# A change to a kernel

A Trainium2 kernel in raw Bass for eight cores. Each change is traced through the code before it is run; then its result is given, and at the end why.

## The inputs

From the reference program:

~~~python
kernel_name = 'mk_recurrent_d1_jaxref_2048_e0c6b1'
~~~

The reference program's inputs, by name, type and shape, before any split over the cores:

~~~text
L0_attn_feat_patch: float32 [8, 2048, 2048]
L0_attn_ln_w: float32 [2048]
L0_attn_ln_b: float32 [2048]
L0_attn_in_proj_W: float32 [96, 2048]
L0_attn_conv_w: float32 [96, 1, 3]
L0_attn_conv_b: float32 [96]
L0_attn_x_proj_W: float32 [38, 96]
L0_attn_dt_proj_W: float32 [96, 6]
L0_attn_dt_proj_b: float32 [96]
L0_attn_A_log: float32 [96, 16]
L0_attn_D_param: float32 [96]
L0_attn_out_proj_W: float32 [2048, 96]
L0_ffn_w1: float32 [5632, 2048]
L0_ffn_w2: float32 [2048, 5632]
L0_ffn_w3: float32 [5632, 2048]
~~~

## The kernel

This version passes the check below. Parts that the changes do not touch are left out, as marked.

~~~python
import numpy as np
from contextlib import ExitStack
import concourse.bass as bass
import concourse.mybir as mybir
from concourse.bass_utils import run_bass_kernel_spmd
F32 = mybir.dt.float32
BF16 = mybir.dt.bfloat16
I16 = mybir.dt.int16
F8 = mybir.dt.float8e4
AF = mybir.ActivationFunctionType
ALU = mybir.AluOpType
AXX = mybir.AxisListType.X
L = 2048
C = 2048
H = 5632
D = 96
NST = 16
RK = 6
EPS = 1e-5
NT = L // 128
NCC = C // 128
HB = 512
NHB = H // HB
NK2 = H // 128
EARLY = 5
WN = float(H * C)
NX = 5
NSTG = 4
HP = H // 4
HL = L // 2
NB = 6
NG = 8
UNITS = [("a", hb, t) for hb in range(EARLY) for t in range(NT)]
# ... lines 34 to 38 left out
U3 = len(UNITS)
for _hb in range(EARLY, NHB):
    for _t in range(NT):
        UNITS += [("a", _hb, _t), ("b", _hb, _t)]
NU = len(UNITS)
UI = {u: i for i, u in enumerate(UNITS)}
AORD = {u: i for i, u in enumerate([x for x in UNITS if x[0] == "a"])}
BORD = {u: i for i, u in enumerate([x for x in UNITS if x[0] == "b"])}
UB = [x for x in UNITS if x[0] == "b"]
NEARLY = EARLY * NT
REP = 8
def gslot_a(j):
    return j if j < NEARLY else NEARLY + j
def gslot_b(k):
    return NEARLY + k
def nstore(g):
    return g // NG if g < NEARLY else g // NG - 1
def nload(g):
    return (g - NEARLY) // NG
WBLK = [("1", hb) for hb in range(EARLY)] + [("3", hb) for hb in W3EARLY]
for _hb in range(EARLY, NHB):
    WBLK += [("1", _hb), ("3", _hb)]
WIDX = {b: i for i, b in enumerate(WBLK)}
def units_of(b):
    return [UI[("a" if b[0] == "1" else "b", b[1], t)] for t in range(NT)]
FIRST_U = {min(units_of(b)): b for b in WBLK}
END_U = {b: max(units_of(b)) for b in WBLK}
PRO = [[] for _ in range(NT)]
AFTER = [[] for _ in range(NU)]
PIECES = []
def _put(where, piece):
    PIECES.append(piece)
    where.append(len(PIECES) - 1)
_m1 = [("m", "1", b, q) for b in range(1, NHB) for q in range(4)]
for _t in range(1, NT - 1):
    for _ in range((_t * 33) // 14 - ((_t - 1) * 33) // 14):
        _put(PRO[_t], _m1.pop(0))
TAIL = []
# ... lines 77 to 90 left out
    elif _u in _pick:
# ... lines 92 to 103 left out
for _hb in range(EARLY, NHB):
    _q = [("q", m, _hb + 1, q) for m in "13" for q in range(4)] if _hb + 1 < NHB else []
    for _t in range(NT):
        _w = AFTER[UI[("b", _hb, _t)]]
        if _q and _t in (0, 1, 3, 4, 6, 7, 9, 10):
# ... lines 109 to 114 left out
            _n = 1 if _t >= 1 and len(_q2) > (30 if _hb == NHB - 3 else 15) else 0
            for _ in range(_n):
                _put(_w, _q2.pop(0))
        elif 1 <= _t <= 8:
            for _ in range(2):
                if _q2:
                    _put(_w, _q2.pop(0))
# ... lines 122 to 125 left out
NP = len(PIECES)
PASS_DONE = {}
QORD = {}
MPASS = {}
_n = 0
for _t in range(NT):
# ... lines 132 to 138 left out
VSUM = {p: i for i, p in enumerate(p for p in TAIL if PIECES[p][0] == "v")}
# ... lines 140 to 160 left out
PASS_END = _n
NQ = len(QORD)
QPIECE = {PIECES[p][1:]: p for p in QORD}
N_AT = 12
N_WQ = 2
N_SP = 17
QX_DIR = list(range(N_AT + N_SP, NK2))
QX_SPL = list(range(N_AT + N_WQ, N_AT + N_SP))
SPILL = list(range(N_AT, N_AT + N_SP))
SPILL_P = {QPIECE[("2", k, 0)]: k for k in SPILL}
SPILL_SLOT = {s: [p for p in SPILL_P if p % NSTG == s] for s in range(NSTG)}
def qx_home(k):
    if k in QX_DIR:
        i = k - QX_DIR[0]
        return i // 2, i % 2
    i = len(QX_DIR) + k - QX_SPL[0]
    return i // 2, i % 2
U_SPL, U_DU, U_BC0 = 20, 26, 34
U_SC0, SCD = 84, 5
SCAN_AT = {U_SC0 + SCD * s: s for s in range(2 * NST)}
EXP_AT = {}
# ... lines 182 to 186 left out
def build_core_program():
    nc = bass.Bass("TRN2", target_bir_lowering=False)
    dr = {}
    def din(name, shp, dt=F32, kind="ExternalInput"):
        dr[name] = nc.dram_tensor(name, list(shp), dt, kind=kind).ap()
# ... lines 192 to 207 left out
    din("h_scr", (L, H), kind="Internal")
    din("a_scr", (EARLY, NT, 128, HB), kind="Internal")
    din("w2q_scr", (NK2, 128, C), F8, kind="Internal")
    din("bc_scr", (REP, 2 * NST + 1, L), kind="Internal")
    wsrc = {"1": dr["w1B"], "3": dr["w3B"]}
    es = ExitStack()
    SB = lambda n, shp, dt=F32: es.enter_context(nc.sbuf_tensor(n, list(shp), dt))
    SEM = lambda n: es.enter_context(nc.semaphore(n))
    qx = SB("qx", (128, NT * C), BF16)
    wq = SB("wq", (128, 4 * 8192), F8)
    stg = SB("stg", (128, NSTG * 2048))
    i16 = SB("i16", (128, 2 * 2048), I16)
    sh = SB("sh", (128, 6 * HB))
    yb = SB("yb", (D, L))
    at = SB("at", (128, 46 * 256))
# ... lines 223 to 236 left out
    hsd = SB("hsd", (128, NT))
# ... lines 238 to 248 left out
    WS = {"1": 0, "3": 1, "2": 2}
# ... lines 250 to 255 left out
    def mcol(p):
        kind, m, b, q = PIECES[p]
        i = MC0[m] + (b if m == "2" else 4 * b + q)
        return mtmp[:, i:i + 1]
# ... lines 260 to 275 left out
    wqf = wq[:].bitcast(F32)
    zT = lambda t: wqf[:, (t % 4) * 2048:(t % 4 + 1) * 2048].rearrange(
        "p (a b) -> p a b", b=128)
    qb = lambda t: sh[:, (t % 3) * 1024:(t % 3 + 1) * 1024].bitcast(I16)
    qbb = lambda t: sh[:, (t % 3) * 1024:(t % 3 + 1) * 1024].bitcast(BF16)
    stg_s = lambda p: stg[:, (p % NSTG) * 2048:(p % NSTG + 1) * 2048]
    stg8 = lambda p: stg_s(p)[:, 0:512].bitcast(F8)
    i16_s = lambda n: i16[:, (n % 2) * 2048:(n % 2 + 1) * 2048]
    wq_s = lambda b: wq[:, (WIDX[b] % 4) * 8192:(WIDX[b] % 4 + 1) * 8192]
    KB = 256
    gs = lambda g: (sh[:, (g % NG) * HB:(g % NG + 1) * HB] if g % NG < 6
                    else (at[:, 44 * KB:46 * KB], sh2[:])[g % NG - 6])
# ... lines 288 to 293 left out
    half = lambda s: slice((s % 2) * HL, (s % 2 + 1) * HL)
    bcd_sb = at[0:2 * NST + RK, 8 * KB:16 * KB]
    ucv = at[0:D, 32 * KB:40 * KB]
    at8 = at[:].bitcast(F8)
    at2 = at[:].bitcast(BF16)
    wq2 = wq[:].bitcast(BF16)
    HT = [at2[:, 0:NK2 * 128], wq2[:, 8192:8192 + NK2 * 128]]
    outproj_sb = at[0:D, 11 * KB:19 * KB]
    qx8 = qx[:].bitcast(F8)
    def w2c(k):
        if k < N_AT:
            return at8[:, 19 * 1024 + k * 2048:19 * 1024 + (k + 1) * 2048]
        if k < N_AT + N_WQ:
            i = k - N_AT
            return wq[:, 27 * 1024 + i * 2048:27 * 1024 + (i + 1) * 2048]
        s, i = qx_home(k)
        return qx8[:, s * 4096 + i * 2048:s * 4096 + (i + 1) * 2048]
    xo = lambda t: wqf[:, (t % 2) * 2048:(t % 2 + 1) * 2048]
    gg = lambda v: sh[:, (v % 3) * HB:(v % 3 + 1) * HB]
    rr = lambda v: sh[:, (3 + v % 3) * HB:(4 + v % 3) * HB]
    ps = [es.enter_context(nc.psum_tensor(f"ps{i}", [128, 512], F32)) for i in range(8)]
    bank = lambda i: ps[i % NB]
    s_cst = SEM("s_cst")
    s_xf = [SEM(f"s_xf{i}") for i in range(NX)]
    s_x = [SEM(f"s_x{i}") for i in range(NX)]
    s_stg = [SEM(f"s_stg{i}") for i in range(NSTG)]
# ... lines 320 to 333 left out
    s_pc = SEM("s_pc")
# ... lines 335 to 337 left out
    s_thr = SEM("s_thr")
    s_q2 = SEM("s_q2")
    s_w2s = [SEM(f"s_w2s{i}") for i in range(NSTG)]
    s_mm = SEM("s_mm")
# ... lines 342 to 344 left out
    s_gs = [SEM(f"s_gs{i}") for i in range(NG)]
# ... lines 346 to 359 left out
    s_ya = SEM("s_ya")
    s_hc = SEM("s_hc")
    s_ht = [SEM(f"s_ht{i}") for i in range(2)]
    s_op = SEM("s_op")
    s_w2l = SEM("s_w2l")
    s_mf = SEM("s_mf")
    s_po = SEM("s_po")
    s_g = SEM("s_g")
    s_ev = SEM("s_ev")
    s_xo = [SEM(f"s_xo{i}") for i in range(2)]
    s_o = [SEM(f"s_o{i}") for i in range(2)]
    NCST = 10
    def bank_wait(eng, i):
        k = i - NB
        if k < 0:
            return
        if k >= NU:
            eng.wait_ge(s_g, k - NU + 1)
        elif UNITS[k][0] == "a":
            eng.wait_ge(s_ea, AORD[UNITS[k]] + 1)
        else:
            eng.wait_ge(s_eb, BORD[UNITS[k]] + 1)
    blk_ctx = nc.Block("main")
    blk = blk_ctx.__enter__()
    @blk.sync
    def _(sy):
        def first_x(t):
            sy.dma_start(out=xt(t), in_=dr["x"][t * 128:(t + 1) * 128, :]
                         ).then_inc(s_xf[t], 16)
        for t in range(NX):
            first_x(t)
        def slot_wait(o):
            if o in VSUM:
                sy.wait_ge(s_vs, VSUM[o] + 1)
            elif o in SPILL_P:
                sy.wait_ge(s_w2s[o % NSTG], 16 * (SPILL_SLOT[o % NSTG].index(o) + 1))
            elif o < NP:
                sy.wait_ge(s_pc, PASS_DONE[o])
            else:
                sy.wait_ge(s_pc, PASS_END + (o - NP) + 1)
        def load_piece(p):
            kind, m, b, q = PIECES[p]
            if p >= NSTG:
                slot_wait(p - NSTG)
            src = dr["w2T"][b] if m == "2" else wsrc[m][b, q]
            sy.dma_start(out=stg_s(p), in_=src).then_inc(s_stg[p % NSTG], 16)
        def load_h(t, j):
            n = 4 * t + j
            p = NP + n
            slot_wait(p - NSTG)
            if j == 0:
                g = gslot_b(BORD[("b", NHB - 1, t)])
                sy.wait_ge(s_gs[g % NG], 16 * (nstore(g) + 1))
            sy.dma_start(out=stg_s(p)[:, 0:HP],
                         in_=dr["h_scr"][t * 128:(t + 1) * 128, j * HP:(j + 1) * HP]
                         ).then_inc(s_stg[p % NSTG], 16)
        def turn_h(t, j):
            n = 4 * t + j
            sy.wait_ge(s_q2, NQ + n + 1)
            if t >= 2 and j == 0:
                sy.wait_ge(s_mf, 4 * (t - 2) + 4)
            sy.dma_start_transpose(
                out=HT[t % 2][:, j * HP:(j + 1) * HP]
                .rearrange("p (a b) -> p a b", b=128),
                in_=i16_s(NQ + n)[:, 0:HP].bitcast(BF16)
            ).then_inc(s_ht[n % 2], 16)
        def load_x(t):
            if t >= 2:
                sy.wait_ge(s_o[t % 2], 64 * (t // 2))
            sy.dma_start(out=xo(t), in_=dr["x"][t * 128:(t + 1) * 128, :]
                         ).then_inc(s_xo[t % 2], 16)
        for t in range(NT):
            for p in PRO[t]:
                load_piece(p)
            if t == 0:
                sy.dma_start(out=inproj_sb, in_=dr["inprojT"][:]).then_inc(s_cst, 16)
                for src, dst in (("lnw", lnw_sb), ("lnb", lnb_sb),
                                 ("Alog", A_sb[:]), ("Dp", Dp_c),
# ... lines 438 to 443 left out
        for u in range(NU):
            for p in AFTER[u]:
                load_piece(p)
            kind, hb, t = UNITS[u]
            if u == U3 + 112:
                sy.wait_ge(s_ya, 2 * NST)
                sy.dma_start(out=outproj_sb, in_=dr["outprojT"][:]).then_inc(s_op, 16)
            if kind == "b" and hb == NHB - 1 and t >= 8:
                if t == 8:
                    for j in range(4):
                        load_h(0, j)
                if t >= 9:
                    turn_h((t - 9) // 4, (t - 9) % 4)
                if 9 <= t <= 12:
                    load_h(1, t - 9)
        turn_h(1, 3)
        sy.wait_ge(s_mm, NU)
        load_x(0)
        for j in range(4):
            load_h(2, j)
        for t in range(NT):
            if t + 1 < NT:
                load_x(t + 1)
            if t >= 1 and t + 1 < NT:
                for j in range(4):
                    turn_h(t + 1, j)
                    if t + 2 < NT:
                        load_h(t + 2, j)
        for i in range(2):
            sy.wait_ge(s_o[i], 64 * (NT // 2))
    @blk.gpsimd
    def _(g):
# ... lines 476 to 493 left out
        def load_bc(s):
            n = s // 2
            if s == 0:
                g.wait_ge(s_bcs, 16 * REP)
                g.wait_ge(s_du, 1)
            if s >= 2:
                g.wait_ge(s_yp, s - 1)
                g.wait_ge(s_ya, s - 1)
            g.dma_start(out=Bn(s), in_=dr["bc_scr"][:, n:n + 1, half(s)]
                        .to_broadcast([REP, D // REP, HL])).then_inc(s_bl[s % 2], 16)
            g.dma_start(out=Cn(s), in_=dr["bc_scr"][:, NST + n:NST + n + 1, half(s)]
                        .to_broadcast([REP, D // REP, HL])).then_inc(s_cl[s % 2], 16)
        def add_y(s):
            g.wait_ge(s_yp, s + 1)
            g.tensor_tensor(yb[:, half(s)], yb[:, half(s)], Cn(s), ALU.add
                            ).then_inc(s_ya, 1)
        for u in range(NU):
# ... lines 511 to 530 left out
            if u >= 2:
                for p in AFTER[u - 2]:
                    if p in SPILL_P:
                        g.wait_ge(s_q2, QORD[p] + 1)
                        g.dma_start(out=dr["w2q_scr"][SPILL_P[p]], in_=stg8(p)
                                    ).then_inc(s_w2s[p % NSTG], 16)
            if kind == "b" and hb == NHB - 1 and t == 0:
                for i in range(NSTG):
                    g.wait_ge(s_w2s[i], 16 * len(SPILL_SLOT[i]))
                for k in range(N_AT, N_AT + N_WQ):
                    g.dma_start(out=w2c(k), in_=dr["w2q_scr"][k]).then_inc(s_w2l, 16)
            if kind == "b" and hb == NHB - 1:
                g.wait_ge(s_mm, u + 1)
                for k in QX_SPL:
                    if qx_home(k)[0] == t:
                        g.dma_start(out=w2c(k), in_=dr["w2q_scr"][k]
                                    ).then_inc(s_w2l, 16)
        for v in range(4 * NT):
            t, cb = v // 4, v % 4
            g.wait_ge(s_ev, v + 1)
            g.dma_start(out=dr["out"][t * 128:(t + 1) * 128, cb * 512:(cb + 1) * 512],
                        in_=xo(t)[:, cb * 512:(cb + 1) * 512]).then_inc(s_o[t % 2], 16)
    @blk.tensor
    def _(pe):
        def in_proj(t):
            g, o = t // 4, (t % 4) * 128
            pe.wait_ge(s_fold, 1)
            if t % 4 == 0 and g >= 2:
                pe.wait_ge(s_ipe, g - 1)
            pe.wait_ge(s_zev, 4 * t + 4)
            for c in range(NCC):
                ins = pe.matmul(ps[6 + g % 2][0:D, o:o + 128],
                                inproj_sb[:, c * D:(c + 1) * D], zT(t)[:, c, :],
                                start=(c == 0), stop=(c == NCC - 1))
            ins.then_inc(s_ip, 1)
        def turn_q(t):
            pe.wait_ge(s_qb, t + 1)
            for b in range(2):
                if t >= 1:
                    pe.wait_ge(s_qev, 2 * (t - 1) + b + 1)
                bk = ps[4 + b][:].bitcast(BF16)
                for c in range(8):
                    ins = pe.transpose(bk[:, c * 128:(c + 1) * 128],
                                       qbb(t)[:, (8 * b + c) * 128:(8 * b + c + 1) * 128],
                                       identb)
                ins.then_inc(s_qt, 1)
# ... lines 577 to 601 left out
        def mean_total(i, m, b):
            pe.wait_ge(s_msum, i)
            pe.matmul(ps[b][:, 0:1], onesm[:], wcol(m), start=True, stop=True
                      ).then_inc(s_mtot, 1)
        def delta_in(j):
            pe.matmul(ps[4 + j][0:D, :], dtT_sb[2 * NST:2 * NST + RK, :],
                      bcd_sb[2 * NST:2 * NST + RK, j * 512:(j + 1) * 512],
                      start=True, stop=True).then_inc(s_pj, 1)
# ... lines 610 to 632 left out
        for u in range(NB, NU):
# ... lines 634 to 636 left out
            for c in range(NCC):
                if u in FIRST_U and c % 4 == 0:
                    pe.wait_ge(s_q2, QORD[QPIECE[(m, hb, c // 4)]] + 1)
                ins = pe.matmul(bank(u)[:], qx[:, t * C + c * 128:t * C + (c + 1) * 128],
                                wq_s((m, hb))[:, c * HB:(c + 1) * HB],
                                start=(c == 0), stop=(c == NCC - 1))
            ins.then_inc(s_mm, 1)
            if u == U_FIN3:
                mean_total(2, "3", 6)
            if u == U_TOT2:
                mean_total(3, "2", 6)
        pe.wait_ge(s_op, 16)
        pe.wait_ge(s_ya, 2 * NST)
        for v in range(4 * NT):
            t, cb = v // 4, v % 4
            cols = slice(cb * 512, (cb + 1) * 512)
            if v >= 2:
                pe.wait_ge(s_ev, v - 1)
            else:
                pe.wait_ge(s_thr, 3)
            pe.matmul(ps[6 + v % 2][:], yb[:, t * 128:(t + 1) * 128], outproj_sb[:, cols],
                      start=True, stop=True).then_inc(s_po, 1)
            bank_wait(pe, NU + v)
            if cb == 0:
                for i in range(2):
                    pe.wait_ge(s_ht[i], 16 * (2 * t + 2))
            if v == 0:
                pe.wait_ge(s_q2, NQ)
                pe.wait_ge(s_w2l, 16 * N_SP)
            for k in range(NK2):
                ins = pe.matmul(bank(NU + v)[:], HT[t % 2][:, k * 128:(k + 1) * 128],
                                w2c(k)[:, cols], start=(k == 0), stop=(k == NK2 - 1))
            ins.then_inc(s_mf, 1)
    @blk.vector
    def _(v):
        def x_stats(t):
            b6 = bst[:, (t % 2) * 24:(t % 2 + 1) * 24]
            if t < NX:
                v.wait_ge(s_xf[t], 16)
            else:
                v.wait_ge(s_x[t % NX], 16 * (t // NX))
            for i in range(4):
                v.bn_stats(b6[:, 6 * i:6 * i + 6], xt(t)[:, i * 512:(i + 1) * 512])
            v.drain()
            v.bn_aggr(mv[:, 2 * t:2 * t + 2], b6).then_inc(s_st, 1)
# ... lines 682 to 704 left out
        def ip_out(g):
            v.wait_ge(s_ip, 4 * g + 4)
            v.tensor_single_scalar(xin[:, g * 512:(g + 1) * 512], ps[6 + g % 2][0:D, :],
                                   bvec_c, ALU.add).then_inc(s_ipe, 1)
# ... lines 709 to 723 left out
        def mean_sum(m):
            v.drain()
            v.wait_ge(s_pc, MPASS[m])
            v.tensor_reduce(wcol(m), mtmp[:, MC0[m]:MC1[m]], AXX, ALU.add
                            ).then_inc(s_msum, 1)
        def mean_scale(i, m):
            v.wait_ge(s_mtot, i)
            v.tensor_scalar(winv(m), ps[3 if m == "1" else 6][:, 0:1], 1.0 / WN, EPS, ALU.mult, ALU.max)
            v.drain()
            if m == "2":
                v.tensor_single_scalar(w2h_c, winv(m), 1.0 / 127.0, ALU.mult)
            else:
                v.tensor_single_scalar((sx1 if m == "1" else sx3)[:], sxi[:], winv(m),
                                       ALU.mult)
            v.reciprocal(wscale(m), winv(m))
            v.drain()
            v.tensor_copy(th[:, 10:11], wscale(m)).then_inc(s_thr, 1)
        def dual_sum(p):
            v.wait_ge(s_stg[p % NSTG], 16 * (p // NSTG + 1))
            src = stg_s(p)[:, 0:1024] if p == D1[-1] else stg_s(p)
            v.tensor_reduce(mcol(p), src, AXX, ALU.add, apply_absolute_value=True)
        def clip_piece(p):
# ... lines 746 to 748 left out
            if m == "2":
                dst = stg8(p) if p in SPILL_P else w2c(b)
                if b == 0:
                    v.wait_ge(s_ya, 2 * NST)
                if b in QX_DIR:
                    v.wait_ge(s_mm, UI[("b", NHB - 1, qx_home(b)[0])] + 1)
            else:
                dst = wq_s((m, b))[:, q * 2048:(q + 1) * 2048]
                i = WIDX[(m, b)]
# ... lines 758 to 763 left out
        def h_scale(t):
            c1 = slice(t, t + 1)
            mx = hst[:, t:t + 1]
            v.drain()
            v.tensor_reduce(mx, hmx[:, t * NHB:(t + 1) * NHB], AXX, ALU.max)
            v.drain()
            v.tensor_scalar(mx, mx, sx3[:, c1], EPS, ALU.mult, ALU.max)
            v.drain()
            v.reciprocal(hst[:, NT + t:NT + t + 1], mx)
            v.tensor_single_scalar(hsd[:, c1], mx, w2h_c, ALU.mult)
            v.drain()
            v.tensor_scalar(hsq[:, c1], hst[:, NT + t:NT + t + 1], sx3[:, c1], 127.0,
                            ALU.mult, ALU.mult).then_inc(s_hc, 1)
        def h_cast(n):
            v.wait_ge(s_pc, PASS_END + n + 1)
            pc = i16_s(NQ + n)[:, 0:HP]
            v.tensor_copy(pc.bitcast(BF16), pc).then_inc(s_q2, 1)
        def tail_sum(p):
            v.wait_ge(s_stg[p % NSTG], 16 * (p // NSTG + 1))
            v.tensor_reduce(mcol(p), stg_s(p), AXX, ALU.add, apply_absolute_value=True
                            ).then_inc(s_vs, 1)
        def bcd_out(j):
            v.wait_ge(s_pj, j + 1)
            v.tensor_copy(bcd_sb[:, j * 512:(j + 1) * 512], ps[j][0:2 * NST + RK, :]
                          ).then_inc(s_pje, 1)
        def delta_out(j):
            v.wait_ge(s_pj, 4 + j + 1)
            v.tensor_single_scalar(spt[:, j * 512:(j + 1) * 512], ps[4 + j][0:D, :],
                                   dtb_c, ALU.add).then_inc(s_pje, 1)
# ... lines 793 to 822 left out
        for u in range(NU):
            kind, hb, t = UNITS[u]
            if kind == "b":
# ... lines 826 to 836 left out
                v.tensor_reduce(hmx[:, t * NHB + hb:t * NHB + hb + 1], gs(g), AXX, ALU.max,
                                apply_absolute_value=True).then_inc(s_hm, 1)
                if hb == NHB - 1:
                    h_scale(t)
                    if t >= 10:
                        h_cast(t - 10)
            if u >= 2:
                for p in AFTER[u - 2]:
                    if PIECES[p][0] == "q":
# ... lines 846 to 876 left out
                    v.tensor_copy(carry_c, Bn(s)[:, HL - 1:HL])
                v.wait_ge(s_cl[s % 2], 16 * (s // 2 + 1))
                v.tensor_tensor(Cn(s), Bn(s), Cn(s), ALU.mult).then_inc(s_yp, 1)
        for n in (6, 7):
            h_cast(n)
        for w in range(4 * NT):
            t, cb = w // 4, w % 4
            c1 = slice(t, t + 1)
            cols = slice(cb * 512, (cb + 1) * 512)
            if cb == 0:
                v.wait_ge(s_xo[t % 2], 16 * (t // 2 + 1))
            if w == 0:
                for i in range(NG):
                    v.wait_ge(s_gs[i], 16 * (len(range(i, NEARLY + NT * NHB, NG)) - 1))
            v.tensor_scalar(rr(w), xo(t)[:, cols], mv[:, 2 * t:2 * t + 1], r1c(t),
                            ALU.subtract, ALU.mult)
            v.wait_ge(s_po, w + 1)
            v.drain()
            v.tensor_tensor(rr(w), ps[6 + w % 2][:], rr(w), ALU.add)
            v.drain()
            v.wait_ge(s_g, w + 1)
            v.tensor_tensor(rr(w), rr(w), gg(w), ALU.mult)
            v.drain()
            v.tensor_tensor(xo(t)[:, cols], rr(w), xo(t)[:, cols], ALU.add).then_inc(s_ev, 1)
            if 1 <= t < NT - 1 and cb in (0, 1):
                for j in (2 * cb, 2 * cb + 1):
                    h_cast(4 * (t + 1) + j)
    @blk.scalar
    def _(sc):
        sc.preload_act_table_set("sqrt_and_others")
        sc.wait_ge(s_gset, 1)
        def x_roots(t):
            va = mv[:, 2 * t + 1:2 * t + 2]
            sc.wait_ge(s_st, t + 1)
            sc.activation(stds[:, 2 * t:2 * t + 1], va, AF.Sqrt, bias=eps_c)
            sc.activation(stds[:, 2 * t + 1:2 * t + 2], va, AF.Sqrt, scale=1.0 + EPS,
                          bias=eps2_c).then_inc(s_sq, 1)
        def z_out(t):
            for b in range(4):
                sc.wait_ge(s_zt, 4 * t + b + 1)
                if t >= 4 and b == 0:
                    sc.wait_ge(s_ip, t - 3)
                sc.activation(zT(t)[:, 4 * b:4 * b + 4, :],
                              ps[b][:].rearrange("p (a b) -> p a b", b=128), AF.Copy
                              ).then_inc(s_zev, 1)
        def q_out(t):
            for b in range(2):
                sc.wait_ge(s_qt, 2 * t + b + 1)
                sc.activation(qx[:, t * C + b * 1024:t * C + (b + 1) * 1024],
                              ps[4 + b][:].bitcast(BF16), AF.Copy).then_inc(s_qev, 1)
        def sum_piece(p):
            sc.wait_ge(s_stg[p % NSTG], 16 * (p // NSTG + 1))
            sc.activation(stg_s(p), stg_s(p), AF.Abs, accum_out=mcol(p)).then_inc(s_pc, 1)
        def scale_piece(p):
            n = QORD[p]
            sc.wait_ge(s_stg[p % NSTG], 16 * (p // NSTG + 1))
            if n >= 2:
                sc.wait_ge(s_q2, n - 1)
            sc.activation(i16_s(n), stg_s(p), AF.Copy, scale=wscale(PIECES[p][1])
                          ).then_inc(s_pc, 1)
        def h_piece(n):
            t = n // 4
            p = NP + n
            sc.wait_ge(s_stg[p % NSTG], 16 * (p // NSTG + 1))
            if n % 4 == 0:
                sc.wait_ge(s_hc, t + 1)
            if n >= 2:
                sc.wait_ge(s_ht[n % 2], 16 * ((n - 2) // 2 + 1))
            else:
                sc.wait_ge(s_q2, NQ - 1 + n)
            sc.activation(i16_s(NQ + n)[:, 0:HP], stg_s(p)[:, 0:HP], AF.Copy,
                          scale=hsq[:, t:t + 1]).then_inc(s_pc, 1)
        def load_gate(k):
            kind, hb, t = UB[k]
            g = gslot_b(k)
            sc.wait_ge(s_gs[g % NG], 16 * nstore(g))
            sc.dma_start(out=gs(g), in_=dr["a_scr"][hb, t]
                         ).then_inc(s_al[g % NG], 16)
        def store_h(k):
            kind, hb, t = UB[k]
            g = gslot_b(k)
            sc.wait_ge(s_hm, k + 1)
            sc.dma_start(out=dr["h_scr"][t * 128:(t + 1) * 128, hb * HB:(hb + 1) * HB],
                         in_=gs(g)).then_inc(s_gs[g % NG], 16)
# ... lines 961 to 980 left out
        sc.activation(i16_s(1).bitcast(BF16), stg_s(p), AF.Abs, accum_out=mcol(p)
                      ).then_inc(s_pc, 1)
# ... lines 983 to 991 left out
        def pass_piece(p):
            if PIECES[p][0] == "m":
                sum_piece(p)
            elif PIECES[p][0] == "q":
                if PIECES[p][1] == "2":
                    sc.wait_ge(s_thr, 3)
                scale_piece(p)
        sc.wait_ge(s_pje, 8)
        sc.activation(delta, spt, AF.Relu, scale=0.001)
# ... lines 1001 to 1005 left out
        for u in range(NU):
# ... lines 1007 to 1051 left out
                sc.activation(A_sb[:], A_sb[:], AF.Copy, scale=-1.0)
                sc.activation(spt, spt, AF.Ln, bias=one_c).then_inc(s_sp, 1)
                sc.preload_act_table_set("silu_and_others")
            if kind == "b" and hb == NHB - 1 and t >= 9:
                h_piece(t - 9)
        store_h(NT * NHB - 1)
        h_piece(7)
        for w in range(4 * NT):
            t, cb = w // 4, w % 4
            sc.wait_ge(s_mf, w + 1)
            if w == 0:
                for i in range(NG):
                    sc.wait_ge(s_gs[i], 16 * (len(range(i, NEARLY + NT * NHB, NG)) - 1))
            if w >= 3:
                sc.wait_ge(s_ev, w - 2)
            sc.activation(gg(w), bank(NU + w)[:], AF.Silu, scale=hsd[:, t:t + 1]
                          ).then_inc(s_g, 1)
            if 1 <= t < NT - 1 and cb in (0, 1):
                for j in (2 * cb, 2 * cb + 1):
                    h_piece(4 * (t + 1) + j)
    blk_ctx.__exit__(None, None, None)
    es.close()
    return nc
_PROG_CACHE = {}
def _get_prog():
    if "nc" not in _PROG_CACHE:
        _PROG_CACHE["nc"] = build_core_program()
    return _PROG_CACHE["nc"]
# ... lines 1080 to 1085 left out
    def blocks(w):
        w = f32(w).reshape(NHB, HB, 4, 4, 128).transpose(0, 2, 4, 3, 1)
        return np.ascontiguousarray(w).reshape(NHB, 4, 128, 4 * HB)
# ... lines 1089 to 1115 left out
~~~

## The check

Each version is built for the chip and then run in the instruction-level simulator with its race detector on. The run must end, and the outputs must be finite and agree with the reference within bounds. A version can fail by a data race, a semaphore race, a deadlock, NaN or inf, wrong values, a read of memory that it has not written, or a refusal by the build. The simulator fills memory that was never written with NaN and refuses most reads of bytes that still belong to an earlier tile. The race detector takes semaphore waits and drains, with what follows from them, as order. Queue order serves between TensorE's matmuls and transposes, except in the row-tile case below; on another engine it does not order a compute instruction's write after an earlier compute instruction's read, whatever the distance. It also counts as data races, when nothing orders them, two engines on one PSUM bank and 32-partition quadrant, reads included; two matmuls from different row tiles of one tiling mode into one bank and quadrant; and two Pool instructions in which different Q7 cores both read or both write the same 16 partitions, the cores being counted from each operand's start partition. A wait on an engine's compute instruction covers its earlier compute instructions. Most reads of SBUF or PSUM bytes last written under another tensor's name are refused, padding included.

## Change 1, to the kernel above

~~~diff
--- before.py
+++ after.py
@@ -7,6 +7,7 @@
 BF16 = mybir.dt.bfloat16
 I16 = mybir.dt.int16
 F8 = mybir.dt.float8e4
+F16 = mybir.dt.float16
 AF = mybir.ActivationFunctionType
 ALU = mybir.AluOpType
 AXX = mybir.AxisListType.X
@@ -115,7 +116,7 @@
             _n = 1 if _t >= 1 and len(_q2) > (30 if _hb == NHB - 3 else 15) else 0
             for _ in range(_n):
                 _put(_w, _q2.pop(0))
-        elif 1 <= _t <= 8:
+        elif _t <= 7:
             for _ in range(2):
                 if _q2:
                     _put(_w, _q2.pop(0))
@@ -161,20 +162,26 @@
 PASS_END = _n
 NQ = len(QORD)
 QPIECE = {PIECES[p][1:]: p for p in QORD}
-N_AT = 12
-N_WQ = 2
-N_SP = 17
-QX_DIR = list(range(N_AT + N_SP, NK2))
-QX_SPL = list(range(N_AT + N_WQ, N_AT + N_SP))
-SPILL = list(range(N_AT, N_AT + N_SP))
-SPILL_P = {QPIECE[("2", k, 0)]: k for k in SPILL}
+KH = NK2 // 2
+QH = KH // 2
+SPILL_P = {QPIECE[("2", k, 0)]: k for k in range(KH, NK2)}
 SPILL_SLOT = {s: [p for p in SPILL_P if p % NSTG == s] for s in range(NSTG)}
-def qx_home(k):
-    if k in QX_DIR:
-        i = k - QX_DIR[0]
-        return i // 2, i % 2
-    i = len(QX_DIR) + k - QX_SPL[0]
-    return i // 2, i % 2
+N_RB = KH - 2
+NP2 = NT // 2
+NQD = 2 * NP2
+P1, P6, P2, P7, P5, P3, P4 = range(1, 8)
+W_U2, W_11, W_U3, W_U4, W_22, W_12, W_21 = range(1, 8)
+LASTREAD = {P6: W_U2, P2: W_11, P7: W_U3, P5: W_22, P3: W_12, P4: W_21}
+NM1 = 7 * NQD
+NPS = 8
+def m_read(m):
+    return 7 * (m // 7) + LASTREAD[m % 7 + 1]
+def pair_done(P):
+    return 14 * (P + 1) if P < NP2 else NM1 + 8 * (P - NP2 + 1)
+def h_tile(n):
+    t = (n % (2 * NT)) // 2
+    return t, (n // (2 * NT)) * KH * 128 + (n % 2) * HP
+NHP = 4 * NT
 U_SPL, U_DU, U_BC0 = 20, 26, 34
 U_SC0, SCD = 84, 5
 SCAN_AT = {U_SC0 + SCD * s: s for s in range(2 * NST)}
@@ -208,6 +215,7 @@
     din("h_scr", (L, H), kind="Internal")
     din("a_scr", (EARLY, NT, 128, HB), kind="Internal")
     din("w2q_scr", (NK2, 128, C), F8, kind="Internal")
+    din("part_scr", (L, C), kind="Internal")
     din("bc_scr", (REP, 2 * NST + 1, L), kind="Internal")
     wsrc = {"1": dr["w1B"], "3": dr["w3B"]}
     es = ExitStack()
@@ -279,6 +287,7 @@
     qb = lambda t: sh[:, (t % 3) * 1024:(t % 3 + 1) * 1024].bitcast(I16)
     qbb = lambda t: sh[:, (t % 3) * 1024:(t % 3 + 1) * 1024].bitcast(BF16)
     stg_s = lambda p: stg[:, (p % NSTG) * 2048:(p % NSTG + 1) * 2048]
+    hst_s = lambda n: stg[:, (n % 2) * 2048:(n % 2) * 2048 + HP]
     stg8 = lambda p: stg_s(p)[:, 0:512].bitcast(F8)
     i16_s = lambda n: i16[:, (n % 2) * 2048:(n % 2 + 1) * 2048]
     wq_s = lambda b: wq[:, (WIDX[b] % 4) * 8192:(WIDX[b] % 4 + 1) * 8192]
@@ -297,20 +306,42 @@
     at8 = at[:].bitcast(F8)
     at2 = at[:].bitcast(BF16)
     wq2 = wq[:].bitcast(BF16)
-    HT = [at2[:, 0:NK2 * 128], wq2[:, 8192:8192 + NK2 * 128]]
-    outproj_sb = at[0:D, 11 * KB:19 * KB]
     qx8 = qx[:].bitcast(F8)
+    qx2 = qx[:].bitcast(F16)
+    stg1 = stg[:].bitcast(F8)
+    HT = [qx2[:, 12 * 1024:12 * 1024 + 2 * KH * 128], qx2[:, 24 * 1024:24 * 1024 + 2 * KH * 128]]
+    S = lambda j: qx2[:, 18 * 1024 + j * QH * 128:18 * 1024 + (j + 1) * QH * 128]
+    def Ah(P, i, half):
+        o = (i * KH + half * QH) * 128
+        return HT[P % 2][:, o:o + QH * 128]
+    T1 = lambda i: wq[:, (16 + i) * 1024:(17 + i) * 1024]
+    T2 = lambda i: qx8[:, i * 1024:(i + 1) * 1024]
+    T3 = lambda i: at8[:, (2 * i + 1) * 1024:(2 * i + 2) * 1024]
+    T4 = lambda i: qx8[:, (12 + i) * 1024:(13 + i) * 1024]
+    outproj_sb = at[0:D, 16 * KB:24 * KB]
     def w2c(k):
-        if k < N_AT:
-            return at8[:, 19 * 1024 + k * 2048:19 * 1024 + (k + 1) * 2048]
-        if k < N_AT + N_WQ:
-            i = k - N_AT
-            return wq[:, 27 * 1024 + i * 2048:27 * 1024 + (i + 1) * 2048]
-        s, i = qx_home(k)
-        return qx8[:, s * 4096 + i * 2048:s * 4096 + (i + 1) * 2048]
-    xo = lambda t: wqf[:, (t % 2) * 2048:(t % 2 + 1) * 2048]
+        if k < KH:
+            return at8[:, k * 2048:(k + 1) * 2048]
+        i = k - KH
+        if i < 8:
+            return wq[:, i * 2048:(i + 1) * 2048]
+        if i < 10:
+            return wq[:, 27 * 1024 + (i - 8) * 2048:27 * 1024 + (i - 7) * 2048]
+        if i < 12:
+            return qx8[:, 60 * 1024 + (i - 10) * 2048:60 * 1024 + (i - 9) * 2048]
+        if i < N_RB:
+            return stg1[:, 16 * 1024 + (i - 12) * 2048:16 * 1024 + (i - 11) * 2048]
+        return at8[:, 40 * 1024 + (i - N_RB) * 2048:40 * 1024 + (i - N_RB + 1) * 2048]
+    B11 = lambda i: w2c(i)[:, 0:1024]
+    B12 = lambda i: w2c(i)[:, 1024:2048]
+    B21 = lambda i: w2c(QH + i)[:, 0:1024]
+    B22 = lambda i: w2c(QH + i)[:, 1024:2048]
+    xo = lambda t: at[:, (t % 2) * 2048:(t % 2 + 1) * 2048]
+    pt = lambda t: at[:, 24 * KB + (t % 2) * 2048:24 * KB + (t % 2 + 1) * 2048]
     gg = lambda v: sh[:, (v % 3) * HB:(v % 3 + 1) * HB]
     rr = lambda v: sh[:, (3 + v % 3) * HB:(4 + v % 3) * HB]
+    cs = lambda q, i: gs(4 * (q % 2) + i)
+    E_21, E_22, E_12, E_11 = range(4)
     ps = [es.enter_context(nc.psum_tensor(f"ps{i}", [128, 512], F32)) for i in range(8)]
     bank = lambda i: ps[i % NB]
     s_cst = SEM("s_cst")
@@ -360,9 +391,17 @@
     s_ya = SEM("s_ya")
     s_hc = SEM("s_hc")
     s_ht = [SEM(f"s_ht{i}") for i in range(2)]
+    s_tf = SEM("s_tf")
+    s_sf = SEM("s_sf")
     s_op = SEM("s_op")
     s_w2l = SEM("s_w2l")
+    s_w2x = SEM("s_w2x")
     s_mf = SEM("s_mf")
+    s_dv = SEM("s_dv")
+    s_ac = SEM("s_ac")
+    s_pa = [SEM(f"s_pa{i}") for i in range(2)]
+    s_pl = [SEM(f"s_pl{i}") for i in range(2)]
+    s_cb = SEM("s_cb")
     s_po = SEM("s_po")
     s_g = SEM("s_g")
     s_ev = SEM("s_ev")
@@ -373,9 +412,7 @@
         k = i - NB
         if k < 0:
             return
-        if k >= NU:
-            eng.wait_ge(s_g, k - NU + 1)
-        elif UNITS[k][0] == "a":
+        if UNITS[k][0] == "a":
             eng.wait_ge(s_ea, AORD[UNITS[k]] + 1)
         else:
             eng.wait_ge(s_eb, BORD[UNITS[k]] + 1)
@@ -403,31 +440,41 @@
                 slot_wait(p - NSTG)
             src = dr["w2T"][b] if m == "2" else wsrc[m][b, q]
             sy.dma_start(out=stg_s(p), in_=src).then_inc(s_stg[p % NSTG], 16)
-        def load_h(t, j):
-            n = 4 * t + j
-            p = NP + n
-            slot_wait(p - NSTG)
-            if j == 0:
-                g = gslot_b(BORD[("b", NHB - 1, t)])
+        def load_h(n):
+            t, col = h_tile(n)
+            if n < 2:
+                slot_wait(max(p for p in range(NP) if p % NSTG == n))
+            else:
+                sy.wait_ge(s_pc, PASS_END + n - 1)
+            if n % 2 == 0:
+                g = gslot_b(BORD[("b", EARLY if n < 2 * NT else NHB - 1, t)])
                 sy.wait_ge(s_gs[g % NG], 16 * (nstore(g) + 1))
-            sy.dma_start(out=stg_s(p)[:, 0:HP],
-                         in_=dr["h_scr"][t * 128:(t + 1) * 128, j * HP:(j + 1) * HP]
-                         ).then_inc(s_stg[p % NSTG], 16)
-        def turn_h(t, j):
-            n = 4 * t + j
+            sy.dma_start(out=hst_s(n), in_=dr["h_scr"][t * 128:(t + 1) * 128, col:col + HP]
+                         ).then_inc(s_stg[n % 2], 16)
+        def turn_h(n):
+            P = n // 4
             sy.wait_ge(s_q2, NQ + n + 1)
-            if t >= 2 and j == 0:
-                sy.wait_ge(s_mf, 4 * (t - 2) + 4)
+            if n % 4 == 0 and P >= 2:
+                sy.wait_ge(s_mf, pair_done(P - 2))
+            if n < 4:
+                sy.wait_ge(s_mm, UI[("b", NHB - 1, 8)] + 1)
+            elif n < 8:
+                sy.wait_ge(s_mm, UI[("b", NHB - 1, 14)] + 1)
             sy.dma_start_transpose(
-                out=HT[t % 2][:, j * HP:(j + 1) * HP]
-                .rearrange("p (a b) -> p a b", b=128),
-                in_=i16_s(NQ + n)[:, 0:HP].bitcast(BF16)
+                out=Ah(P, n // 2 % 2, n % 2).rearrange("p (a b) -> p a b", b=128),
+                in_=i16_s(NQ + n)[:, 0:HP].bitcast(F16)
             ).then_inc(s_ht[n % 2], 16)
         def load_x(t):
             if t >= 2:
                 sy.wait_ge(s_o[t % 2], 64 * (t // 2))
             sy.dma_start(out=xo(t), in_=dr["x"][t * 128:(t + 1) * 128, :]
                          ).then_inc(s_xo[t % 2], 16)
+            for i in range(2):
+                sy.wait_ge(s_pa[i], 64 * (t // 2 + 1))
+            if t >= 2:
+                sy.wait_ge(s_ev, 4 * (t - 2) + 4)
+            sy.dma_start(out=pt(t), in_=dr["part_scr"][t * 128:(t + 1) * 128, :]
+                         ).then_inc(s_pl[t % 2], 16)
         for t in range(NT):
             for p in PRO[t]:
                 load_piece(p)
@@ -445,30 +492,30 @@
             for p in AFTER[u]:
                 load_piece(p)
             kind, hb, t = UNITS[u]
-            if u == U3 + 112:
-                sy.wait_ge(s_ya, 2 * NST)
+            if kind == "b" and hb == NHB - 1 and t >= 9:
+                n = t - 9
+                if t == 9:
+                    load_h(0)
+                    load_h(1)
+                turn_h(n)
+                load_h(n + 2)
+        for n in range(7, NHP):
+            if n == 4 * (NP2 + 1):
+                sy.wait_ge(s_mf, NM1)
+                for i in range(KH - N_RB):
+                    sy.dma_start(out=w2c(KH + N_RB + i), in_=dr["w2q_scr"][KH + N_RB + i]
+                                 ).then_inc(s_w2x, 16)
                 sy.dma_start(out=outproj_sb, in_=dr["outprojT"][:]).then_inc(s_op, 16)
-            if kind == "b" and hb == NHB - 1 and t >= 8:
-                if t == 8:
-                    for j in range(4):
-                        load_h(0, j)
-                if t >= 9:
-                    turn_h((t - 9) // 4, (t - 9) % 4)
-                if 9 <= t <= 12:
-                    load_h(1, t - 9)
-        turn_h(1, 3)
-        sy.wait_ge(s_mm, NU)
-        load_x(0)
-        for j in range(4):
-            load_h(2, j)
-        for t in range(NT):
-            if t + 1 < NT:
-                load_x(t + 1)
-            if t >= 1 and t + 1 < NT:
-                for j in range(4):
-                    turn_h(t + 1, j)
-                    if t + 2 < NT:
-                        load_h(t + 2, j)
+                load_x(0)
+            P = n // 4 - NP2 - 1
+            if n % 4 == 0 and P >= 0:
+                load_x(2 * P + 1)
+            turn_h(n)
+            if n + 2 < NHP:
+                load_h(n + 2)
+            if n % 4 == 3 and P >= 0:
+                load_x(2 * P + 2)
+        load_x(NT - 1)
         for i in range(2):
             sy.wait_ge(s_o[i], 64 * (NT // 2))
     @blk.gpsimd
@@ -534,17 +581,31 @@
                         g.wait_ge(s_q2, QORD[p] + 1)
                         g.dma_start(out=dr["w2q_scr"][SPILL_P[p]], in_=stg8(p)
                                     ).then_inc(s_w2s[p % NSTG], 16)
-            if kind == "b" and hb == NHB - 1 and t == 0:
-                for i in range(NSTG):
-                    g.wait_ge(s_w2s[i], 16 * len(SPILL_SLOT[i]))
-                for k in range(N_AT, N_AT + N_WQ):
-                    g.dma_start(out=w2c(k), in_=dr["w2q_scr"][k]).then_inc(s_w2l, 16)
-            if kind == "b" and hb == NHB - 1:
-                g.wait_ge(s_mm, u + 1)
-                for k in QX_SPL:
-                    if qx_home(k)[0] == t:
-                        g.dma_start(out=w2c(k), in_=dr["w2q_scr"][k]
-                                    ).then_inc(s_w2l, 16)
+        g.wait_ge(s_mm, NU)
+        for i in range(NSTG):
+            g.wait_ge(s_w2s[i], 16 * len(SPILL_SLOT[i]))
+        g.wait_ge(s_pc, PASS_END)
+        for i in range(2):
+            for w in range(4):
+                g.dma_start(out=w2c(KH + 4 * i + w), in_=dr["w2q_scr"][KH + 4 * i + w]
+                            ).then_inc(s_w2l, 16)
+        def store_part(q, e, i, h):
+            t, cb = 2 * (q // 2) + i, q % 2 + 2 * h
+            g.dma_start(out=dr["part_scr"][t * 128:(t + 1) * 128, cb * 512:(cb + 1) * 512],
+                        in_=cs(q, e)).then_inc(s_pa[q % 2], 16)
+        for q in range(NQD):
+            if 1 <= q <= 4:
+                for i in range(8 + 3 * (q - 1), 8 + 3 * q):
+                    g.dma_start(out=w2c(KH + i), in_=dr["w2q_scr"][KH + i]
+                                ).then_inc(s_w2l, 16)
+            g.wait_ge(s_dv, 7 * q + W_11)
+            store_part(q, E_11, 0, 0)
+            g.wait_ge(s_dv, 7 * q + W_22)
+            store_part(q, E_22, 1, 1)
+            g.wait_ge(s_dv, 7 * q + W_12)
+            store_part(q, E_12, 0, 1)
+            g.wait_ge(s_dv, 7 * q + W_21)
+            store_part(q, E_21, 1, 0)
         for v in range(4 * NT):
             t, cb = v // 4, v % 4
             g.wait_ge(s_ev, v + 1)
@@ -645,28 +706,72 @@
                 mean_total(2, "3", 6)
             if u == U_TOT2:
                 mean_total(3, "2", 6)
-        pe.wait_ge(s_op, 16)
-        pe.wait_ge(s_ya, 2 * NST)
+        def wait_read(m):
+            if m % 7 + 1 == P1:
+                pe.wait_ge(s_ac, m // 7 + 1)
+            else:
+                pe.wait_ge(s_dv, m_read(m))
+        def product(q, i, lhs, rhs):
+            m = 7 * q + i - 1
+            if m >= NPS:
+                wait_read(m - NPS)
+            elif m < NB:
+                bank_wait(pe, NU + (m - NU) % NB)
+            for c in range(QH):
+                ins = pe.matmul(ps[m % NPS][:], lhs[:, c * 128:(c + 1) * 128],
+                                rhs(c)[:, (q % 2) * 512:(q % 2 + 1) * 512],
+                                start=(c == 0), stop=(c == QH - 1))
+            ins.then_inc(s_mf, 1)
+        pe.wait_ge(s_q2, NQ)
+        pe.wait_ge(s_tf, 4 * QH)
+        for q in range(NQD):
+            P = q // 2
+            if q % 2 == 0:
+                for i in range(2):
+                    pe.wait_ge(s_ht[i], 16 * (2 * P + 2))
+            product(q, P1, Ah(P, 0, 0), B11)
+            pe.wait_ge(s_sf, 4 * P + 2)
+            product(q, P6, S(1), T2)
+            product(q, P2, Ah(P, 0, 1), B21)
+            pe.wait_ge(s_sf, 4 * P + 3)
+            product(q, P7, S(2), T3)
+            product(q, P5, S(0), T1)
+            pe.wait_ge(s_sf, 4 * P + 4)
+            product(q, P3, S(3), B22)
+            product(q, P4, Ah(P, 1, 1), T4)
+        def out_proj(v):
+            t, cb = v // 4, v % 4
+            if v >= 2:
+                pe.wait_ge(s_ev, v - 1)
+            else:
+                pe.wait_ge(s_dv, 7 * NQD)
+            pe.matmul(ps[6 + v % 2][:], yb[:, t * 128:(t + 1) * 128],
+                      outproj_sb[:, cb * 512:(cb + 1) * 512],
+                      start=True, stop=True).then_inc(s_po, 1)
+        pe.wait_ge(s_w2l, 16 * N_RB)
         for v in range(4 * NT):
             t, cb = v // 4, v % 4
             cols = slice(cb * 512, (cb + 1) * 512)
-            if v >= 2:
-                pe.wait_ge(s_ev, v - 1)
+            if v >= NB:
+                pe.wait_ge(s_cb, v - NB + 1)
             else:
-                pe.wait_ge(s_thr, 3)
-            pe.matmul(ps[6 + v % 2][:], yb[:, t * 128:(t + 1) * 128], outproj_sb[:, cols],
-                      start=True, stop=True).then_inc(s_po, 1)
-            bank_wait(pe, NU + v)
-            if cb == 0:
+                wait_read(NM1 - NPS + v)
+            if t % 2 == 0 and cb == 0:
                 for i in range(2):
-                    pe.wait_ge(s_ht[i], 16 * (2 * t + 2))
+                    pe.wait_ge(s_ht[i], 16 * (2 * (NP2 + t // 2) + 2))
+            for k in range(KH):
+                if v == 0 and k == N_RB:
+                    pe.wait_ge(s_w2x, 16 * (KH - N_RB))
+                lhs = Ah(NP2 + t // 2, t % 2, k // QH)
+                c = k % QH
+                ins = pe.matmul(bank(v)[:], lhs[:, c * 128:(c + 1) * 128],
+                                w2c(KH + k)[:, cols], start=(k == 0), stop=(k == KH - 1))
+            ins.then_inc(s_mf, 1)
             if v == 0:
-                pe.wait_ge(s_q2, NQ)
-                pe.wait_ge(s_w2l, 16 * N_SP)
-            for k in range(NK2):
-                ins = pe.matmul(bank(NU + v)[:], HT[t % 2][:, k * 128:(k + 1) * 128],
-                                w2c(k)[:, cols], start=(k == 0), stop=(k == NK2 - 1))
-            ins.then_inc(s_mf, 1)
+                pe.wait_ge(s_op, 16)
+            else:
+                out_proj(v - 1)
+        out_proj(4 * NT - 1)
     @blk.vector
     def _(v):
         def x_stats(t):
@@ -750,8 +855,6 @@
                 dst = stg8(p) if p in SPILL_P else w2c(b)
                 if b == 0:
                     v.wait_ge(s_ya, 2 * NST)
-                if b in QX_DIR:
-                    v.wait_ge(s_mm, UI[("b", NHB - 1, qx_home(b)[0])] + 1)
             else:
                 dst = wq_s((m, b))[:, q * 2048:(q + 1) * 2048]
                 i = WIDX[(m, b)]
@@ -777,7 +880,30 @@
         def h_cast(n):
             v.wait_ge(s_pc, PASS_END + n + 1)
             pc = i16_s(NQ + n)[:, 0:HP]
-            v.tensor_copy(pc.bitcast(BF16), pc).then_inc(s_q2, 1)
+            v.tensor_copy(pc.bitcast(F16), pc).then_inc(s_q2, 1)
+        def w2_sum(n):
+            f, i = n // QH, n % QH
+            if i == 0:
+                v.drain()
+            if f == 0:
+                v.tensor_tensor(T1(i), B12(i), B11(i), ALU.subtract, saturate=False).then_inc(s_tf, 1)
+            elif f == 1:
+                v.tensor_tensor(T2(i), B22(i), T1(i), ALU.subtract, saturate=False).then_inc(s_tf, 1)
+            elif f == 2:
+                v.tensor_tensor(T4(i), B21(i), T2(i), ALU.subtract, saturate=False).then_inc(s_tf, 1)
+            else:
+                v.tensor_tensor(T3(i), B22(i), B12(i), ALU.subtract, saturate=False).then_inc(s_tf, 1)
+        def h_sum(P, j):
+            if j == 0:
+                for i in range(2):
+                    v.wait_ge(s_ht[i], 16 * (2 * P + 2))
+                v.tensor_tensor(S(0), Ah(P, 1, 0), Ah(P, 1, 1), ALU.add).then_inc(s_sf, 1)
+            elif j == 1:
+                v.tensor_tensor(S(1), S(0), Ah(P, 0, 0), ALU.subtract).then_inc(s_sf, 1)
+            elif j == 2:
+                v.tensor_tensor(S(2), Ah(P, 0, 0), Ah(P, 1, 0), ALU.subtract).then_inc(s_sf, 1)
+            else:
+                v.tensor_tensor(S(3), Ah(P, 0, 1), S(1), ALU.subtract).then_inc(s_sf, 1)
         def tail_sum(p):
             v.wait_ge(s_stg[p % NSTG], 16 * (p // NSTG + 1))
             v.tensor_reduce(mcol(p), stg_s(p), AXX, ALU.add, apply_absolute_value=True
@@ -838,8 +964,16 @@
                                 apply_absolute_value=True).then_inc(s_hm, 1)
                 if hb == NHB - 1:
                     h_scale(t)
-                    if t >= 10:
-                        h_cast(t - 10)
+                    if t >= 9:
+                        h_cast(t - 9)
+                    for n in range(3 * t, min(3 * t + 3, 4 * QH)):
+                        w2_sum(n)
+                    if t == NT - 2:
+                        v.wait_ge(s_mm, UI[("b", NHB - 1, 11)] + 1)
+                        v.drain()
+                        for j in range(4):
+                            h_sum(0, j)
+                            v.drain()
             if u >= 2:
                 for p in AFTER[u - 2]:
                     if PIECES[p][0] == "q":
@@ -877,17 +1011,40 @@
                     v.tensor_copy(carry_c, Bn(s)[:, HL - 1:HL])
                 v.wait_ge(s_cl[s % 2], 16 * (s // 2 + 1))
                 v.tensor_tensor(Cn(s), Bn(s), Cn(s), ALU.mult).then_inc(s_yp, 1)
-        for n in (6, 7):
-            h_cast(n)
-        for w in range(4 * NT):
+        for i in range(NG):
+            v.wait_ge(s_gs[i], 16 * (len(range(i, NEARLY + NT * NHB, NG)) - 1))
+        for q in range(NQD):
+            P, e = q // 2, q % 2
+            n0 = 4 * P + 6 + 2 * e
+            b = lambda i: ps[(7 * q + i - 1) % NPS][:]
+            def add(i, dst, x, y):
+                v.drain()
+                v.wait_ge(s_mf, 7 * q + i)
+                v.tensor_tensor(dst, x, y, ALU.add).then_inc(s_dv, 1)
+            if q >= 2:
+                v.wait_ge(s_pa[e], 64 * (q // 2))
+            u2, u3, u4 = cs(q, E_22), cs(q, E_21), cs(q, E_12)
+            v.wait_ge(s_ac, q + 1)
+            add(P6, u2, b(P6), cs(q, E_11))
+            add(P2, cs(q, E_11), b(P2), cs(q, E_11))
+            add(P7, u3, b(P7), u2)
+            if n0 < NHP:
+                h_cast(n0)
+            add(P5, u4, b(P5), u2)
+            add(P5, cs(q, E_22), b(P5), u3)
+            add(P3, cs(q, E_12), b(P3), u4)
+            if n0 + 1 < NHP:
+                h_cast(n0 + 1)
+            if e == 1 and P + 1 < NP2:
+                for j in range(4):
+                    v.drain()
+                    h_sum(P + 1, j)
+            add(P4, cs(q, E_21), b(P4), u3)
+        def finish(w):
             t, cb = w // 4, w % 4
-            c1 = slice(t, t + 1)
             cols = slice(cb * 512, (cb + 1) * 512)
             if cb == 0:
                 v.wait_ge(s_xo[t % 2], 16 * (t // 2 + 1))
-            if w == 0:
-                for i in range(NG):
-                    v.wait_ge(s_gs[i], 16 * (len(range(i, NEARLY + NT * NHB, NG)) - 1))
             v.tensor_scalar(rr(w), xo(t)[:, cols], mv[:, 2 * t:2 * t + 1], r1c(t),
                             ALU.subtract, ALU.mult)
             v.wait_ge(s_po, w + 1)
@@ -898,9 +1055,22 @@
             v.tensor_tensor(rr(w), rr(w), gg(w), ALU.mult)
             v.drain()
             v.tensor_tensor(xo(t)[:, cols], rr(w), xo(t)[:, cols], ALU.add).then_inc(s_ev, 1)
-            if 1 <= t < NT - 1 and cb in (0, 1):
-                for j in (2 * cb, 2 * cb + 1):
-                    h_cast(4 * (t + 1) + j)
+        for i in range(2):
+            v.wait_ge(s_pa[i], 64 * NP2)
+        for w in range(4 * NT):
+            t, cb = w // 4, w % 4
+            cols = slice(cb * 512, (cb + 1) * 512)
+            if cb == 0:
+                v.wait_ge(s_pl[t % 2], 16 * (t // 2 + 1))
+            v.wait_ge(s_mf, NM1 + w + 1)
+            v.tensor_tensor(pt(t)[:, cols], bank(w)[:], pt(t)[:, cols], ALU.add
+                            ).then_inc(s_cb, 1)
+            if w >= 1:
+                finish(w - 1)
+            n = 4 * NP2 + 6 + w // 2
+            if w % 2 == 1 and n < NHP:
+                h_cast(n)
+        finish(4 * NT - 1)
     @blk.scalar
     def _(sc):
         sc.preload_act_table_set("sqrt_and_others")
@@ -935,16 +1105,15 @@
             sc.activation(i16_s(n), stg_s(p), AF.Copy, scale=wscale(PIECES[p][1])
                           ).then_inc(s_pc, 1)
         def h_piece(n):
-            t = n // 4
-            p = NP + n
-            sc.wait_ge(s_stg[p % NSTG], 16 * (p // NSTG + 1))
-            if n % 4 == 0:
+            t = h_tile(n)[0]
+            sc.wait_ge(s_stg[n % 2], 16 * (len(range(n % 2, NP, NSTG)) + n // 2 + 1))
+            if n % 2 == 0:
                 sc.wait_ge(s_hc, t + 1)
             if n >= 2:
                 sc.wait_ge(s_ht[n % 2], 16 * ((n - 2) // 2 + 1))
             else:
                 sc.wait_ge(s_q2, NQ - 1 + n)
-            sc.activation(i16_s(NQ + n)[:, 0:HP], stg_s(p)[:, 0:HP], AF.Copy,
+            sc.activation(i16_s(NQ + n)[:, 0:HP], hst_s(n), AF.Copy,
                           scale=hsq[:, t:t + 1]).then_inc(s_pc, 1)
         def load_gate(k):
             kind, hb, t = UB[k]
@@ -1052,23 +1221,30 @@
                 sc.activation(A_sb[:], A_sb[:], AF.Copy, scale=-1.0)
                 sc.activation(spt, spt, AF.Ln, bias=one_c).then_inc(s_sp, 1)
                 sc.preload_act_table_set("silu_and_others")
-            if kind == "b" and hb == NHB - 1 and t >= 9:
-                h_piece(t - 9)
+            if kind == "b" and hb == NHB - 1 and t >= 8 and t - 8 < 6:
+                h_piece(t - 8)
         store_h(NT * NHB - 1)
-        h_piece(7)
+        for q in range(NQD):
+            if q >= 2:
+                sc.wait_ge(s_pa[q % 2], 64 * (q // 2))
+            sc.wait_ge(s_mf, 7 * q + P1)
+            sc.activation(cs(q, E_11), ps[7 * q % NPS][:], AF.Copy).then_inc(s_ac, 1)
+            for n in (4 * (q // 2) + 6 + 2 * (q % 2), 4 * (q // 2) + 7 + 2 * (q % 2)):
+                if n < NHP:
+                    h_piece(n)
+        for i in range(2):
+            sc.wait_ge(s_pa[i], 64 * NP2)
         for w in range(4 * NT):
             t, cb = w // 4, w % 4
-            sc.wait_ge(s_mf, w + 1)
-            if w == 0:
-                for i in range(NG):
-                    sc.wait_ge(s_gs[i], 16 * (len(range(i, NEARLY + NT * NHB, NG)) - 1))
+            cols = slice(cb * 512, (cb + 1) * 512)
+            sc.wait_ge(s_cb, w + 1)
             if w >= 3:
                 sc.wait_ge(s_ev, w - 2)
-            sc.activation(gg(w), bank(NU + w)[:], AF.Silu, scale=hsd[:, t:t + 1]
+            sc.activation(gg(w), pt(t)[:, cols], AF.Silu, scale=hsd[:, t:t + 1]
                           ).then_inc(s_g, 1)
-            if 1 <= t < NT - 1 and cb in (0, 1):
-                for j in (2 * cb, 2 * cb + 1):
-                    h_piece(4 * (t + 1) + j)
+            n = 4 * NP2 + 6 + w // 2
+            if w % 2 == 0 and n < NHP:
+                h_piece(n)
     blk_ctx.__exit__(None, None, None)
     es.close()
     return nc
~~~

### Trace

**Step 1. The hunks, in order.**
- F16 is added. The last "2" pieces move from t 1..8 to t 0..7.
- N_AT and its companions give way to KH=22, QH=11, N_RB=20, NP2=8, NQD=16, NM1=112, NHP=64. Spills become k 22..43.
- `part_scr` is added, and `hst_s` uses stg slots 0 and 1.
- HT, S, T2 and T4 go to qx, T1 to wq, T3 to at. `w2c`, `outproj_sb`, `xo`, `pt` and `cs` get new homes.
- Semaphores s_tf, s_sf, s_w2x, s_dv, s_ac, s_pa, s_pl and s_cb are added. `bank_wait` loses its s_g arm.
- Sync: `load_h`, `turn_h` and `load_x` are rewritten. Pool: reloads and `store_part`.
- PE: seven products per q on eight banks, then the second half of K on six.
- Vector: `w2_sum`, `h_sum`, the adds and `finish`. The casts start at t>=9.
- Scalar: P1 copies into `cs`, a new `h_piece` schedule, and its s_gs waits at w==0 removed.

**Step 2. Is the algebra right?** T1=B12-B11, T2=B22-T1, T3=B22-B12, T4=B21-T2. S0=A21+A22, S1=S0-A11, S2=A11-A21, S3=A12-S1. The adds form C11=P1+P2, U2=P1+P6, U3=U2+P7, C22=U3+P5, C12=U2+P5+P3, C21=U3+P4. With T4 negated this is Winograd's form. If the weights are ternary, the T values stay within ±4, and the S values within about 4·127=508, exact in fp16. `store_part` writes cb=q%2+2h, matching the 1024-column halves.

**Step 3. Do the new homes collide?** In qx bytes: T2 0..11K, T4 12..23K, HT[0] 24..35K, S 36..47K, HT[1] 48..59K, w2c rows 60..64K. All are disjoint. A qx tile is 4 KiB. T2(0) is n=11, written at t=3 over tile 0. T4(10) is n=32, written at t=10 over tile 5. HT[0] covers tiles 6 to 8, and `turn_h` waits for s_mm of unit ("b",10,8). HT[1] covers tiles 12 to 14, and the wait is on t=14. S reaches tile 11, and Vector waits on t=11. These close.

T1 lies in wq 16..27K. WBLK appears to have 22 entries, so the last two use slots 0 and 1, and slots 2 and 3 belonged to hb=9. w2c rows i<8 go to wq 0..16K after `g.wait_ge(s_mm, NU)`. Rows 12..19 go to stg slots 2 and 3 after the spills and PASS_END. The last two rows overwrite at 40..44K after `s_mf` reaches 112.

**Step 4. Are the T sums ordered?** `w2_sum` drains at n=0, 11, 22 and 33. T3 overwrites B12 in place, 33 sums after T1 read it and with drains between. The last sum is n=43, at t=14, so s_tf reaches 44 before unit 351 is evacuated. The body of `clip_piece` is partly left out, so its writes of w2c are taken as shown by `dst`.

**Step 5. The h pieces: do producers and consumers count alike?** Scalar issues `h_piece(t - 8)` for t=8..13, which is n=0..5. Its q loop then issues n=4P+6+2e and the next one: q=0 gives 6 and 7, q=1 gives 8 and 9, q=15 gives 36 and 37. The final loop gives 38..63. That is 64 pieces, each once.

Vector casts `h_cast(t - 9)` under `if t >= 9` with no upper limit. t=9 gives 0, t=12 gives 3, t=15 gives 6. Its q loop starts with `n0 = 4 * P + 6 + 2 * e`, which is 6 at q=0. So n=6 is cast twice, and 65 casts are made for 64 pieces.

**Step 6. Does the first cast of 6, at t=15, deadlock?** It waits for s_pc >= PASS_END+7, which `h_piece(6)` gives in Scalar's q=0, after s_mf>=1. PE's first product needs s_ht 32 (turns 0..3, cast by t=12), s_tf 44 (t=14) and `bank_wait(pe, NU+2)`, which is k=348 and bank 0. Vector evacuates that before it blocks. `store_h` of the last unit needs s_hm, incremented before `h_scale`. `h_piece(6)` needs load 6, issued at sync's t=13, and s_ht[0]>=48, from turn 4. All can be met, so there is no hang here.

**Step 7. What follows from the second cast?** The first one brings s_q2 to NQ+7, which is exactly what `turn_h(6)` waits for. That DMA then reads `i16_s(NQ+6)`. At q=0, after P7's add, Vector runs `v.tensor_copy(pc.bitcast(F16), pc)` on the same bytes. Its s_pc wait is already met. Between them Vector waits on s_gs, s_ac and s_mf up to 3, and none of those implies that s_ht[0] reached the count of turn 6. PE's q=0 needs only turns 0..3. The DMA read and the Vector write are therefore unordered.

The second cast also reads fp16 bit patterns as integers. It raises s_q2 to NQ+8, so `turn_h(7)` may read slot 7 before `h_cast(7)` has written it. From then on every turn runs one cast early.

**Step 8. Do the removed s_gs waits matter?** Scalar's q=0 writes `cs(0, E_11)`, which is gs(3), and q=1 writes gs(7), which is sh2. Neither has a wait when q<2 except s_mf>=1 and s_mf>=8. The last `store_h` is g=255, slot 7, a DMA reading gs(7), issued by Scalar just before the loop. Its completion is s_gs[7]. Vector waits for it before its own q loop, but does s_mf>=8 depend on Vector's loop? The products m=0..7 wait on bank evacuation, s_ht, s_tf and s_sf up to 4. The s_sf values come from `h_sum(0, j)` at t=14. None is later than Vector's s_gs waits. `load_h` at this point waits only for early stores of hb=5.

So Scalar's copy into gs(7) is unordered with the store's read of it. Issue order on the queue does not help: the Trainium skill's DMA page ("DMA: Bandwidth & Descriptors") gives the completion semaphore as the only ordering an author has. Slot 3 (g=251, t=11) has the same gap, unless one of the unseen Scalar lines waits; slot 7 has no unseen line after its store.

**Step 9. The rest, briefly.** Reuse of `cs` for q>=2 waits for 64·(q//2) on s_pa, four stores per q of one parity. PSUM reuse at m>=8 waits on s_ac or on the LASTREAD count: P5's last reader is W_22=5, P6's is W_U2=1. `load_x` waits s_mf 112 before it takes at, and `pt` at 24K words upward spans at columns 6144..10240, clear of `xo` at 0..4096 and of w2c's last rows at 10240..11264. Outproj at columns 4096..6144 fits. The argument `saturate=False` is not described by the Trainium skill, and no refusal can be based on it.

**Step 10. Weighing.** Two faults stand on printed lines. Scalar's first P1 copies reuse gate slots whose h stores nobody has awaited on that path. Piece 6 is cast twice, in place, beside the transposing DMA that reads it. Both are unordered accesses to SBUF. The store race comes first in program order, and the wrong values and the early turns come after it. A hang was followed and does not arise. The expected outcome is a data race reported around the start of the product loop.

Verdict before the run: it fails with a data race (chance of passing: 4 in 100).

### Result

The version failed with a data race.

~~~text
RaceCondition: Single-core race (core 0)
WRITE(sh) without proper synchronization with prior op READ(sh) that updates s_gs3 to 496, but this WRITE only waited on s_gs3 >= 480. The prior op is SDMA packets on HWDGE queue of Activation (qActDynamicHW) engines 0,1,2,3,4,5,6,7,8,9,10,11,12,13,14,15 (#315 on engine 0).
Prior Instruction I-17330 : ACT DMACopy out=[dt.float32@h_scr_set+7934976:[[5632, 128], [1, 512]]] in=[dt.float32@sh_set+1536:[[3072, 128], [1, 512]]] queue=qActDynamicHW mode=Copy oob_is_err=True cce_op=AluOpType.bypass single_packet=False ant_dge_precooked=True  update:S[s_gs3]+=16
Current Instruction I-17356 : ACT Activation out=[dt.float32@sh_set+1536:[[3072, 128], [1, 512]]] in=[dt.float32@ps0_set:[[512, 128], [1, 512]], 0, 1, 0] func=ActivationFunctionType.Copy  update:S[s_ac]++1
~~~

## Trying a fix

Step 8 found this: slot 3's last store (g=251) raises s_gs3 to 496, and Scalar's q=0 copy into cs(0, E_11) holds only 480. Scalar needs the final s_gs counts before its q loop. The second cast of piece 6, steps 5 and 7, needs an upper bound too.

~~~diff
--- before.py
+++ after.py
@@ -965,5 +965,5 @@
                 if hb == NHB - 1:
                     h_scale(t)
-                    if t >= 9:
+                    if 9 <= t < NT - 1:
                         h_cast(t - 9)
                     for n in range(3 * t, min(3 * t + 3, 4 * QH)):
@@ -1225,4 +1225,6 @@
                 h_piece(t - 8)
         store_h(NT * NHB - 1)
+        for i in range(NG):
+            sc.wait_ge(s_gs[i], 16 * (len(range(i, NEARLY + NT * NHB, NG)) - 1))
         for q in range(NQD):
             if q >= 2:
~~~

Each slot's final count is 16 * (32 - 1) = 496, reached by stores already issued on Scalar, so the waits can end and cover slots 3 and 7. The casts become 0 to 5, then 6 to 37, then 38 to 63: 64 for 64 pieces. Turn 6 now waits for the cast in q=0, which PE's first products do not need. The remaining risk is a fault hidden until now in the product loop, the refilled buffers or left-out lines. Chance of passing: 80 in 100.

The patched version passed the check.

The run confirms that the two hunks together pass; it was not run on a chip, and neither hunk was tested alone. The waits cure the store race by ordering the copies after the stores' completion. Scalar's copy at q = 0 needs only slot 3's wait and its copy at q = 1 only slot 7's, so the patch orders the first copy after seven slots' stores that it need not wait for. "already issued on Scalar" rests partly on left-out lines: the `a_scr` stores are not printed.

## Why change 1 failed

The rule is that issue order on the queue does not order a DMA's read of SBUF before a compute engine's later write; a wait for its full completion count, made by the writing engine or reaching it through other semaphores, does; the Trainium skill's "DMA: Bandwidth & Descriptors" agrees. Before the change, Scalar waited for every s_gs at w == 0, ahead of its first `gg` write. The change deleted that loop from Scalar and kept such a loop only in Vector, moved in front of its q loop. On a chip nothing stops the copy overwriting h values still being stored, so harm is possible there too, though not run.

The trace in hindsight. Step 8 decided it. It left slot 3 open to a wait in left-out Scalar lines and held slot 7 certain; the message settles slot 3. Slot 7's gap follows from the code, but no message reports it.

Step 7 is false in "s_mf up to 3": P7 is 4, so Vector has waited for s_mf up to 4 there. Its conclusion holds.

Step 6's "Vector evacuates that" is false for unit 348, an "a" unit whose evacuation lines are left out: Scalar evacuates it.

Step 9 is false in "24K words": `pt` starts at 24·KB = 6144 words, which is 24 KiB. The columns it then gives are right.

The second fault, piece 6 cast twice (7 + 58 = 65 casts for 64 pieces), is real in the code, but no run showed it. The patched version lacks it, through `if 9 <= t < NT - 1:`.

To carry over. When a change gives buffers still read by outstanding stores to a new writer and removes an engine's completion waits, check that each engine's first write to them is ordered after the last store's full count, by its own wait or through another engine's. When two loops share a numbered series of casts, count where one ends and the next begins.
